# A change to a kernel

A Trainium2 kernel in Tile. Each change is traced through the code before it is run; then its result is given, and at the end why.

## The inputs

From the reference program:

~~~python
kernel_name = 'mk_macaron_d1_jaxref_r8_867f2d'
_drawn_inputs = setup_inputs
def setup_inputs(seed: int=0):
    np.random.seed(seed)
    _w = jnp.asarray
    def _L0_attn_setup():
        import jax, jax.numpy as jnp
        import numpy as np
        B, L, D = (2, 256, 128)
        H, HD = (16, 64)
        LD = 32
        key = jax.random.key(seed)
        ks = jax.random.split(key, 6)
        s = lambda fan_in: 1.0 / np.sqrt(fan_in)
        x_bld = jax.random.normal(ks[0], (B, L, D), dtype=jnp.float32)
        Wq = jax.random.normal(ks[1], (D, H, HD), dtype=jnp.float32) * s(D)
        Wkv_down = jax.random.normal(ks[2], (D, LD), dtype=jnp.float32) * s(D)
        Wk_up = jax.random.normal(ks[3], (LD, H, HD), dtype=jnp.float32) * s(LD)
        Wv_up = jax.random.normal(ks[4], (LD, H, HD), dtype=jnp.float32) * s(LD)
        Wout = jax.random.normal(ks[5], (H, HD, D), dtype=jnp.float32) * s(H * HD)
        return {'x_bld': x_bld, 'Wq': Wq, 'Wkv_down': Wkv_down, 'Wk_up': Wk_up, 'Wv_up': Wv_up, 'Wout': Wout}
    _L0_attn_in = _L0_attn_setup()
    def _L0_ffn_setup():
        import jax, jax.numpy as jnp
        import numpy as np
        INT4_QMAX = 7.0
        def simulate_quantize_int4(w):
            scale = jnp.max(jnp.abs(w)) / INT4_QMAX
            q = jnp.clip(jnp.round(w / scale), -8.0, 7.0)
            return q * scale
        key = jax.random.key(seed)
        k_x, k_w, k_bias, k_a, k_b = jax.random.split(key, 5)
        d_in, features, rank = (128, 128, 16)
        x = jax.random.normal(k_x, (4, 1024, d_in), dtype=jnp.float32)
        kernel = jax.random.normal(k_w, (d_in, features), dtype=jnp.float32)
        bias = jax.random.normal(k_bias, (features,), dtype=jnp.float32)
        a = jax.random.normal(k_a, (d_in, rank), dtype=jnp.float32) * (1.0 / np.sqrt(d_in))
        b = jax.random.normal(k_b, (rank, features), dtype=jnp.float32) * 0.01
        return {'x': x, 'kernel': kernel, 'bias': bias, 'a': a, 'b': b}
    _L0_ffn_in = _L0_ffn_setup()
    _d = {'L0_attn_x_bld': _L0_attn_in['x_bld'], 'L0_attn_Wq': _L0_attn_in['Wq'], 'L0_attn_Wkv_down': _L0_attn_in['Wkv_down'], 'L0_attn_Wk_up': _L0_attn_in['Wk_up'], 'L0_attn_Wv_up': _L0_attn_in['Wv_up'], 'L0_attn_Wout': _L0_attn_in['Wout'], 'L0_ffn_kernel': _L0_ffn_in['kernel'], 'L0_ffn_bias': _L0_ffn_in['bias'], 'L0_ffn_a': _L0_ffn_in['a'], 'L0_ffn_b': _L0_ffn_in['b']}
    _x0 = _d['L0_attn_x_bld']
    _d['L0_attn_x_bld'] = jax.random.normal(jax.random.fold_in(jax.random.key(seed), 1), (16, 512, 128), dtype=_x0.dtype)
    del _x0
    return _d
def setup_inputs(seed=0):
    import zlib
    import numpy as np
    out = dict(_drawn_inputs(seed))
    spreads = {}
    factors = {'L0_ffn_a': 8.0, 'L0_ffn_b': 8.0}
    for name, (base, spread) in spreads.items():
        noise = np.random.default_rng([zlib.crc32(name.encode()), seed]).standard_normal(out[name].shape)
        drawn = base * np.exp(spread * noise) if base else spread * noise
        out[name] = jnp.asarray(drawn.astype(out[name].dtype))
    for name, factor in factors.items():
        out[name] = (out[name] * factor).astype(out[name].dtype)
    return out
~~~

## The kernel

This version passes the check below. Parts that the changes do not touch are left out, as marked.

~~~python
import math
from collections import deque
from contextlib import ExitStack
import concourse.bass as bass
import concourse.tile as tile
from concourse import bass_isa, mybir
from concourse.bass import ts
from concourse.masks import make_causal_mask, make_identity
from concourse._compat import with_exitstack
F32 = mybir.dt.float32
BF16 = mybir.dt.bfloat16
AF = mybir.ActivationFunctionType
ALU = mybir.AluOpType
AX = mybir.AxisListType
PSUM = bass.MemoryType.PSUM
P = 128
EPS = 1e-5
MASK = -1e30
ROUND = 12582912.0
@with_exitstack
def macaron_kernel(
    ctx: ExitStack,
# ... lines 23 to 34 left out
):
    nc = tc.nc
    B, L, D = x.shape
    LD = wkv.shape[1]
    R = ffn_b.shape[0]
    HD = 64
    H = wq_t.shape[0] // HD
    NT = L // P
    NW = H * HD // P
    HG = P // LD
    NG = H // HG
    assert D == P and NT * P == L and L <= 512 and HG == 4 and H % HG == 0
    scale = HD**-0.5
    assert scale == 0.125
    const = ctx.enter_context(tc.tile_pool(name="const", bufs=1))
    small = ctx.enter_context(tc.tile_pool(name="small", bufs=6))
    io = ctx.enter_context(tc.tile_pool(name="io", bufs=3))
    act2 = ctx.enter_context(tc.tile_pool(name="act2", bufs=2))
    probs = ctx.enter_context(tc.tile_pool(name="probs", bufs=2))
    dram = ctx.enter_context(tc.tile_pool(name="dram", bufs=4, space=bass.MemoryType.DRAM))
    ps_t = ctx.enter_context(tc.tile_pool(name="ps_t", bufs=4, space=PSUM))
    ps_s = ctx.enter_context(tc.tile_pool(name="ps_s", bufs=2, space=PSUM))
    def bank(name):
        return ps_t.tile([P, 512], F32, tag="tx", name=name)
    def two_banks(name):
        return ps_s.tile([P, 2, 512], F32, tag="sx", name=name)
    between = deque()
    def take(name):
        return between.popleft()(name) if between else bank(name)
    ctx.enter_context(tc.manual_schedule())
    nc.scalar.preload_act_table_set("natural_log_exp_and_others")
    def load_x(b):
        x_sb = io.tile([P, NT, D], F32, tag="x", name=f"x_{b}")
        nc.sync.dma_start(x_sb, x[b].rearrange("(t p) d -> p t d", p=P))
        return x_sb
    def load_blocks(src, name):
        z = act2.tile([P, L // LD, LD], F32, tag=f"z_{name[0]}", name=f"z_{name}", bufs=2 if name[0] == "a" else 1)
        for j in range(HG):
            nc.sync.dma_start(
                z[ts(j, LD), :, :], src.rearrange("(n r) d -> r n d", r=LD)[:, :, ts(j, LD)]
            )
        return z
    xs, zs = {0: load_x(0)}, {0: None}
    w_sb = const.tile([P, D], F32, tag="w_sb", name="w_sb")
    nc.scalar.dma_start(w_sb, ffn_w)
    a_sb = const.tile([R, D], F32, tag="a_sb", name="a_sb")
    nc.scalar.dma_start(a_sb, ffn_a_t)
    b_sb = const.tile([R, D], F32, tag="b_sb", name="b_sb")
    nc.scalar.dma_start(b_sb, ffn_b)
    bias_sb = const.tile([P, D], F32, tag="bias_sb", name="bias_sb")
    nc.scalar.dma_start(bias_sb, ffn_bias.partition_broadcast(P))
    wkv_sb = const.tile([P, LD], F32, tag="wkv_sb", name="wkv_sb")
    nc.scalar.dma_start(wkv_sb, wkv)
    def load_heads(src, n, name):
        t = const.tile([P, NW, n], F32, tag=name, name=name)
        nc.sync.dma_start(t, src.rearrange("(t p) n -> p t n", p=P))
        return t
    wq_sb = load_heads(wq_t, D, "wq_sb")
    wk_sb = load_heads(wk_t, LD, "wk_sb")
    xs[1] = load_x(1)
    zs[1] = load_blocks(x[1], "a1")
    wv_sb = load_heads(wv_t, LD, "wv_sb")
    wo_sb = load_heads(wout, D, "wo_sb")
    ident = const.tile([P, P], F32, tag="ident", name="ident")
    make_identity(nc, ident)
    ones_f = const.tile([P, P], F32, tag="ones_f", name="ones_f")
    nc.vector.memset(ones_f, 1.0)
    terms = []
    for k in range(2):
        t3 = const.tile([P, NT, P], BF16, tag=f"terms{k}", name=f"terms{k}")
        nc.vector.memset(t3, 0.0)
        terms.append(t3)
    ones_u = const.tile([P, 2, P], BF16, tag="ones_u", name="ones_u")
    eps = const.tile([P, 1], F32, tag="eps", name="eps")
    nc.vector.memset(eps, EPS)
    centre = const.tile([P, P], F32, tag="centre", name="centre")
    nc.vector.tensor_scalar(centre, ident, -1.0 / D, None, ALU.add)
    ident_b = const.tile([P, P], BF16, tag="ident_b", name="ident_b")
    nc.vector.tensor_copy(ident_b, ident)
    eye_b = const.tile([P, LD], BF16, tag="eye_b", name="eye_b")
    for h in range(HG):
        rows = slice(h * LD, (h + 1) * LD)
        nc.vector.tensor_copy(eye_b[rows, :], ident[rows, ts(h, LD)])
    eye2_b = const.tile([P, 2, LD], BF16, tag="eye2_b", name="eye2_b")
    for k in range(2):
        nc.vector.tensor_copy(eye2_b[:, k, :], eye_b)
    for u in range(2):
        pick = const.tile([P, 1], F32, tag=f"pick{u}", name=f"pick{u}")
        nc.vector.tensor_reduce(pick, ident.rearrange("p (h c) -> p c h", c=LD)[:, 3 * u : 3 * u + 3, :], AX.XY, ALU.max)
        nc.vector.tensor_scalar(ones_u[:, u, :], ones_f, pick, None, ALU.mult)
    mask_w = const.tile([P, NT, P], BF16, tag="mask_w", name="mask_w")
    nc.gpsimd.memset(mask_w, 0.0)
    def masks():
        for h in range(HG):
            rows = slice(h * LD, (h + 1) * LD)
            nc.gpsimd.affine_select(
                mask_w[rows, :, :], mask_w[rows, :, :], pattern=[[-LD, NT], [1, P]],
                compare_op=ALU.is_ge, fill=MASK, base=0, channel_multiplier=-1,
            )
    def keep_clock(n):
        idle = bank("idle")
        for _ in range(n):
            nc.tensor.matmul(idle[:, :P], lhsT=ident, rhs=ident, start=True, stop=True)
    def split(v, n, name):
        c = const.tile([P, n], F32, tag=f"{name}_c", name=f"{name}_c")
        hi = const.tile([P, n], F32, tag=f"{name}_hi", name=f"{name}_hi")
        lo = const.tile([P, n], F32, tag=f"{name}_lo", name=f"{name}_lo")
        nc.vector.tensor_scalar(c, v, 4097.0, None, ALU.mult)
        nc.vector.tensor_tensor(hi, c, v, ALU.subtract)
        nc.vector.tensor_tensor(hi, c, hi, ALU.subtract)
        nc.vector.tensor_tensor(lo, v, hi, ALU.subtract)
        return hi, lo
    def divisor(den, name):
        rden = const.tile([P, 1], F32, tag=f"{name}_r", name=f"{name}_r")
        nc.vector.reciprocal(rden, den)
        nden = const.tile([P, 1], F32, tag=f"{name}_n", name=f"{name}_n")
        nc.vector.tensor_scalar(nden, den, -1.0, None, ALU.mult)
        return (rden, *split(nden, 1, f"{name}_sd"))
    def divide(num, den, n, name):
        rden, d_hi, d_lo = den
        q = const.tile([P, n], F32, tag=f"{name}_q", name=f"{name}_q")
        nc.vector.tensor_scalar(q, num, rden, None, ALU.mult)
        q_hi, q_lo = split(q, n, f"{name}_sq")
        rest = const.tile([P, n], F32, tag=f"{name}_e", name=f"{name}_e")
        nc.vector.scalar_tensor_tensor(rest, q_hi, d_hi, num, ALU.mult, ALU.add)
        nc.vector.scalar_tensor_tensor(rest, q_hi, d_lo, rest, ALU.mult, ALU.add)
        nc.vector.scalar_tensor_tensor(rest, q_lo, d_hi, rest, ALU.mult, ALU.add)
        nc.vector.scalar_tensor_tensor(rest, q_lo, d_lo, rest, ALU.mult, ALU.add)
        nc.vector.scalar_tensor_tensor(q, rest, rden, q, ALU.mult, ALU.add)
        return q
    seven = const.tile([P, 1], F32, tag="seven", name="seven")
    nc.vector.memset(seven, 7.0)
    seven = divisor(seven, "qs")
    w_eff = const.tile([P, D], F32, tag="w_eff", name="w_eff")
    def largest_of_rows():
        wmax = const.tile([P, 1], F32, tag="wmax", name="wmax")
        nc.vector.tensor_reduce(wmax, w_sb, AX.X, ALU.max, apply_absolute_value=True)
        return wmax
    def largest_weight(wmax):
        tp = take("wmax_t")
        nc.tensor.transpose(tp[:1, :P], wmax, ident)
        top = const.tile([1, 1], F32, tag="wtop", name="wtop")
        nc.vector.tensor_reduce(top, tp[:1, :P], AX.X, ALU.max)
        row = const.tile([1, P], F32, tag="wrow", name="wrow")
        nc.vector.tensor_scalar(row, ones_f[:1, :], top, None, ALU.mult)
        tp = take("wrow_t")
        nc.tensor.transpose(tp[:, :1], row, ident[:1, :1])
        wmax_all = const.tile([P, 1], F32, tag="wmax_all", name="wmax_all")
        nc.vector.tensor_copy(wmax_all, tp[:, :1])
        return wmax_all
    def quantised(qscale, ab):
        quant = divide(w_sb, divisor(qscale, "qw"), D, "qw")
        nc.vector.tensor_scalar(quant, quant, ROUND, -ROUND, ALU.add, ALU.add)
        nc.vector.tensor_scalar(quant, quant, 7.0, -8.0, ALU.min, ALU.max)
        nc.vector.tensor_scalar(quant, quant, qscale, None, ALU.mult)
        nc.vector.tensor_tensor(w_eff, ab[:, :D], quant, ALU.add)
        nc.vector.tensor_scalar(w_eff, w_eff, 0.5, None, ALU.mult)
    w_mid = const.tile([P, D], F32, tag="w_mid", name="w_mid")
    def centred():
        mid = take("w_mid_ps")
        nc.tensor.matmul(mid[:, :D], lhsT=centre, rhs=w_eff, start=True, stop=True)
        nc.vector.tensor_copy(w_mid, mid[:, :D])
    wqk = const.tile([P, NW, 2, LD], F32, tag="wqk", name="wqk")
    wqk_flat = wqk.rearrange("p t r c -> p (t r c)")
    wqk_raw = act2.tile([P, L], F32, tag="osb", name="wqk_raw", bufs=4)[:, : NW * 2 * LD].rearrange(
        "p (t r c) -> p t r c", r=2, c=LD)
    wqk_ps = two_banks("wqk_ps")
    def query_weights():
        for t in range(NW):
            for r in range(2):
                rows = slice(r * HD, (r + 1) * HD)
                nc.tensor.matmul(
                    wqk_ps[:, r, ts(t, LD)], lhsT=wq_sb[rows, t, :], rhs=wk_sb[rows, t, :],
                    start=True, stop=True,
                )
    def query_weights_out():
        for r in range(2):
            nc.scalar.activation(
                wqk_raw[:, :, r, :], wqk_ps[:, r, : NW * LD].rearrange("p (t c) -> p t c", c=LD), AF.Copy, scale=scale
            )
    def centred_query_weights():
        mid = bank("wqk_mid")
        product(mid, centre, wqk_raw.rearrange("p t r c -> p (t r c)"))
        nc.scalar.copy(wqk_flat, mid)
    wvo = const.tile([P, NG, D], F32, tag="wvo", name="wvo")
    def value_weights():
        for r in range(2):
            rows = slice(r * HD, (r + 1) * HD)
            acc = take(f"wvo_ps{r}")
            for g in range(NG):
                for j in range(r, HG, 2):
                    nc.tensor.matmul(
                        acc[ts(j, LD), ts(g, D)], lhsT=wv_sb[rows, (g * HG + j) // 2, :],
                        rhs=wo_sb[rows, (g * HG + j) // 2, :], start=True, stop=True,
                    )
            for j in range(r, HG, 2):
                nc.vector.tensor_copy(
                    wvo[ts(j, LD), :, :], acc[ts(j, LD), : NG * D].rearrange("p (g d) -> p g d", d=D)
                )
            yield
    wkv4 = const.tile([P, HG, LD], F32, tag="wkv4", name="wkv4")
    wkv4_flat = wkv4.rearrange("p j c -> p (j c)")
    def latent_weights():
        mid = bank("wkv_mid")[:, :LD]
        nc.tensor.matmul(mid, lhsT=centre, rhs=wkv_sb, start=True, stop=True)
        nc.scalar.copy(wkv4, mid.unsqueeze(1).to_broadcast([P, HG, LD]))
    bias_bc = bias_sb.unsqueeze(1).to_broadcast([P, NT, D])
    COLUMNS = {"c": 0, "b": NT, "a": 2 * NT}
    def ln_tile(name):
        return {
            "name": name,
            "stats": small.tile([P, 3 * NT, nc.vector.BN_STATS_DIM], F32, tag="stats", name=f"st_{name}", bufs=4),
            "mv": small.tile([P, 3 * NT, 2], F32, tag="mv", name=f"mv_{name}", bufs=4),
            "y": small.tile([P, 3 * NT], F32, tag="y", name=f"y_{name}", bufs=4),
            "e": small.tile([P, 3 * NT], F32, tag="e", name=f"e_{name}", bufs=4),
            "r": small.tile([P, 3 * NT], F32, tag="r", name=f"r_{name}", bufs=4),
        }
    def ln_stats(src, ln, what, blocks):
        c = COLUMNS[what]
        for t in blocks:
            nc.vector.bn_stats(ln["stats"][:, c + t, :], src[:, t, :])
        for t in blocks:
            nc.vector.bn_aggr(ln["mv"][:, c + t, :], ln["stats"][:, c + t, :])
    def columns(ln, whats):
        c = [COLUMNS[w] for w in whats]
        cols = slice(min(c), max(c) + NT)
        return [ln[k][:, cols] for k in ("y", "e", "r")] + [ln["mv"][:, cols, 1]]
    def ln_rstd(ln, whats):
        y, _, _, var = columns(ln, whats)
        nc.scalar.activation(y, var, AF.Ln, bias=eps)
        nc.scalar.activation(y, y, AF.Exp, scale=-0.5)
    def ln_newton(ln, whats):
        y, e, r, var = columns(ln, whats)
        nc.vector.scalar_tensor_tensor(e, var, EPS, y, ALU.add, ALU.mult)
        nc.vector.scalar_tensor_tensor(e, e, -0.5, y, ALU.mult, ALU.mult)
        nc.vector.scalar_tensor_tensor(r, e, 1.5, y, ALU.add, ALU.mult)
    def rstd(ln, what, t):
        return ln["r"][:, COLUMNS[what] + t : COLUMNS[what] + t + 1]
    def ln_scale(src, name, ln):
        xn = act2.tile([P, NT, D], F32, tag="xn", name=f"xn_{name}")
        for t in range(NT):
            nc.scalar.activation(xn[:, t, :], src[:, t, :], AF.Copy, scale=rstd(ln, "b", t))
        return xn
    def by_way_of_dram(src, name):
        there = dram.tile([L, D], F32, tag=f"blocks_{name[0]}", name=f"blocks_{name}", bufs=2)
        nc.sync.dma_start(there.rearrange("(t p) d -> p t d", p=P), src)
        return load_blocks(there, name)
    def turn_blocks(z, name, tag):
        xt = act2.tile([P, L], F32, tag=tag, name=f"{tag}_{name}")
        nc.vector.transpose(xt, z.rearrange("p n c -> p (n c)"))
        return xt
    def turn(src, name, tag):
        tp = take(f"tp_{name}")
        for t in range(NT):
            nc.tensor.transpose(tp[:, ts(t, P)], src[:, t, :], ident)
        xt = act2.tile([P, L], F32, tag=tag, name=f"{tag}_{name}")
        nc.scalar.copy(xt, tp[:, :L])
        return xt
    def with_bias(src, name, engine):
        xb = act2.tile([P, NT, D], F32, tag="xb", name=f"xb_{name}")
        engine.tensor_tensor(xb, src, bias_bc, ALU.add)
        return xb
    def product(dst, w, mv, start=True, stop=True):
        for h in range(HG):
            nc.tensor.matmul(
                dst[ts(h, LD), :], lhsT=w[:, ts(h, LD)], rhs=mv, start=start, stop=stop, skip_group_check=True
            )
    def ffn(xt, ln, xb, name, tag, bufs):
        fp = take(f"fp_{name}").rearrange("p (t d) -> p t d", d=D)
        for t in range(NT):
            product(fp[:, t, :], xt[:, ts(t, P)], w_mid)
        dst = io.tile([P, NT, D], F32, tag=tag, name=f"{tag}_{name}", bufs=bufs)
        for t in range(NT):
            nc.vector.scalar_tensor_tensor(
                dst[:, t, :], fp[:, t, :], rstd(ln, name[0], t), xb[:, t, :], ALU.mult, ALU.add
            )
        return dst
    lns = {}
    def ln_of(what, b):
        w = b + {"c": 2, "b": -2, "a": -3}[what]
        if w not in lns:
            lns[w] = ln_tile(f"w{w}")
        return lns[w]
    def normalised(w):
        whats = [k for k, b in (("c", w - 2), ("b", w + 2), ("a", w + 3)) if 0 <= b < (B - 2 if k == "c" else B)]
        if not whats:
            return
        ln_rstd(lns[w], whats)
        yield
        ln_newton(lns[w], whats)
        yield
    def front(b, st):
        x_sb, z = xs.pop(b), zs.pop(b)
        na, nb = f"a{b}", f"b{b}"
        la = ln_of("a", b) if b > 2 else early["a", b]
        lb = ln_of("b", b) if b > 1 else early["b", b]
        if 0 < b < B - 1:
            xs[b + 1] = load_x(b + 1)
            zs[b + 1] = load_blocks(x[b + 1], f"a{b + 1}")
        ln_stats(x_sb, la, "a", (0, 1))
        yield
        ln_stats(x_sb, la, "a", (2, 3))
        yield
        if b == 0:
            xt = turn(x_sb, na, "xt_a")
            yield
        xb = with_bias(x_sb, na, nc.gpsimd if b > 1 else nc.vector)
        yield
        if b:
            xt = turn_blocks(z, na, "xt_a")
            yield
        x1 = st["x1"] = ffn(xt, la, xb, na, "x1", 5)
        yield
        ln_stats(x1, lb, "b", (0, 1))
        yield
        ln_stats(x1, lb, "b", (2, 3))
        yield
        xn = ln_scale(x1, nb, lb)
        if b:
            z = by_way_of_dram(xn, nb)
        yield
        xnt = turn_blocks(z, nb, "xnt_b") if b else turn(xn, nb, "xnt_b")
        yield
        mp = take(f"kt_ps_{b}")
        product(mp[:, :L], wkv4_flat, xnt)
        kt = st["kt"] = act2.tile([P, L], F32, tag="kt", name=f"kt_{b}", bufs=3)
        nc.vector.tensor_copy(kt, mp[:, :L])
        def query(g):
            mp = take(f"qt_ps_{b}_{g}")
            product(mp, wqk_flat[:, ts(g, P)], xnt)
            if g % 2 == 0:
                st["qt", g] = act2.tile([P, 2, L], F32, tag="qt", name=f"qt_{b}_{g}", bufs=4)
            nc.scalar.copy(st["qt", g - g % 2][:, g % 2, :], mp)
        yield
        query(0)
        yield
        query(1)
        yield
        query(2)
        yield
        query(3)
        yield
        mp = take(f"lat_ps_{b}")[:, : NT * LD].rearrange("p (t c) -> p t c", c=LD)
        for t in range(NT):
            nc.tensor.transpose(mp[:, t, :], kt[:LD, ts(t, P)], ident[:LD, :LD])
        lat = st["lat"] = act2.tile([P, NT, LD], F32, tag="lat", name=f"lat_{b}", bufs=3)
        nc.vector.tensor_copy(lat, mp)
        yield
    FRONT_STEPS = (-31, -30.5, -28, -21, -19.25, -16, -16, -13, -9, -3.25, -2, -1, 3, 4, 5.75)
    SECOND_STEPS = (-9.5, -8.5, -7, -4, -3.25, -2, -1, 3, 4, 5.75)
    THIRD_STEPS = (-18.5, -18.5, -18, -17.5, -17.25, -16, -16) + FRONT_STEPS[7:]
    FOURTH_STEPS = (-27, -26, -25) + FRONT_STEPS[3:]
    TAIL_STEPS = (1.75, 2.5, 2.75, 3.5, 7, 7, 7.75)
    NORMALISED_STEPS = (5, 6)
    def tail(b, st, late=False):
        x2 = io.tile([P, NT, D], F32, tag="x2", name=f"x2_{b}")
        nm = f"c{b}"
        ln = ln_tile(nm) if late else ln_of("c", b)
        for half in (0, 1):
            yp = take(f"yp_{b}_{half}")[:, : 2 * D]
            for t in (0, 1):
                for g in range(NG):
                    product(yp[:, ts(t, D)], st["ot"][:, g, ts(2 * half + t, P)], wvo[:, g, :],
                            t == 0 and g == 0, g == NG - 1)
            nc.vector.tensor_tensor(
                x2[:, ts(half, 2), :], yp.rearrange("p (t d) -> p t d", d=D), st["x1"][:, ts(half, 2), :], ALU.add
            )
            if half and not late:
                z = by_way_of_dram(x2, nm)
            yield
            ln_stats(x2, ln, "c", (2 * half, 2 * half + 1))
            yield
        if late:
            xt = turn(x2, nm, "xt_c")
            yield
            ln_rstd(ln, "c")
            yield
            ln_newton(ln, "c")
        xb = with_bias(x2, nm, nc.gpsimd)
        yield
        if not late:
            xt = turn_blocks(z, nm, "xt_c")
            yield
        x3 = ffn(xt, ln, xb, nm, "x3", 3)
        nc.sync.dma_start(out[b].rearrange("(t p) d -> p t d", p=P), x3)
        yield
    STEP = ((0, 0), (1, 0), (2, 0), (1, 1), (0, 1))
    T_BLOCKS = (((0, 0, 512, 0),), ((3, 384, 128, 0), (1, 128, 384, P)))
    def s_parts(sc, st, g, kind, u, pair, masks_last):
# ... lines 424 to 426 left out
        for s in range(NT):
            for k in range(2):
                rows = ts(2 * pair + k, LD)
                small_.append((diag[:, k, :, ts(s, LD)], mask_w[rows, s, :],
                               eye2_b[rows, : diag.shape[2], :], not masks_last and s == 0, masks_last))
        for i, v, col in (((3, u, 0),), ((2, u, 0), (0, u, 384)), ((1, 0, 0), (1, 1, 256)))[kind]:
            n = (i + 1) * P
            for k in range(2):
                rows = ts(2 * pair + k, LD)
                large.append((sc[:, k, col : col + n], st["qt", g][rows, v, ts(i, P)], st["kt"][rows, :n],
                              masks_last and len(large) < 2, not masks_last))
        return large + small_ if masks_last else small_ + large
    def t_parts(sc, st, g, kind, u, pair, maxima_last=False):
        first = not maxima_last
        small_, large = [], []
        for k in range(2):
            h = 2 * pair + k
            rows = ts(h, LD)
            tx = sc[k]
            if kind < 2:
                for n_, (j, q0, n, col) in enumerate(T_BLOCKS[kind]):
                    small_.append((tx[:, col : col + n], ones_u[h * LD : h * LD + 6, u, :],
                                   st["rows", g][h * LD : h * LD + 6, q0 : q0 + n],
                                   first and n_ == 0, maxima_last))
                    large.append((tx[:, col : col + n], st["kt"][rows, ts(j, P)],
                                  st["qt", g][rows, u, q0 : q0 + n], maxima_last and n_ == 0, first))
            else:
                both = tx.rearrange("p (b u n) -> p u b n", b=2, u=2)
# ... lines 455 to 466 left out
    def probabilities(st, g, kind):
        if ("pt", kind, g) not in st:
            st["pt", kind, g] = probs.tile(
                [P, 4, HG, P], F32, tag=f"pt{kind}", name=f"pt{kind}_{st['b']}_{g}", bufs=1 if kind == 2 else 2
            )
        return st["pt", kind, g]
    def merge(*streams):
        at = [0.0] * len(streams)
        streams = [deque(seq) for seq in streams]
        while any(streams):
            k = min((k for k in range(len(streams)) if streams[k]), key=lambda k: at[k])
            for _ in range(2):
                dst, w, mv, first, last = streams[k].popleft()
                nc.tensor.matmul(dst, lhsT=w, rhs=mv, start=first, stop=last, skip_group_check=True)
            at[k] += math.prod(mv.shape[1:]) * (1 if mv.dtype == BF16 else 4)
    def find_maxima(sx, st, g, kind, u, pair):
        if ("nmax", g) not in st:
            st["nmax", g] = small.tile([P, NT, HG, 2], F32, tag="nmax", name=f"nmax_{st['b']}_{g}")
# ... lines 485 to 495 left out
    def exponentials(tx, st, g, kind, u, pair):
        pt = probabilities(st, g + (u if kind < 2 else 0), kind)
        if isinstance(tx, list):
            for k in range(2):
                nc.scalar.activation(
                    pt[:, :, 2 * pair + k, :], tx[k].rearrange("p (b n) -> p b n", n=P), AF.Exp
                )
        else:
            nc.scalar.activation(
                pt[:, :, ts(pair, 2), :].rearrange("p b k n -> p k b n"),
                tx.rearrange("p k (b n) -> p k b n", n=P), AF.Exp,
            )
    def zeros(st, g, kind, u, heads=slice(0, 4)):
        pt = st["pt", kind, g + (u if kind < 2 else 0)]
        diag = pt[:, : (1 if kind == 0 else 2), heads].rearrange("p b k n -> p (b k) n")
        nc.gpsimd.affine_select(
            diag, diag, pattern=[[0, diag.shape[1]], [1, P]], compare_op=ALU.is_ge,
            fill=0.0, base=0, channel_multiplier=-1,
        )
    def burst(n, s_at, t_at):
# ... lines 516 to 534 left out
        if t_at:
            zeros(*t_at, *t_kind)
    def late_burst(t_at, i, apart=True):
        t_kind = STEP[i]
        name = f"tx_late{i}"
        tt = [[bank(name), bank(name)] if apart else two_banks(name), two_banks(name)]
        merge(*(t_parts([tt[k][:, j, :] for j in range(2)] if k or not apart else tt[k], *t_at, *t_kind, k)
                for k in range(2)))
        for k in range(2):
            exponentials(tt[k], *t_at, *t_kind, k)
            if i == 4:
                zeros(*t_at, *t_kind, ts(k, 2))
        if i < 4:
            zeros(*t_at, *t_kind)
    def maxima(st, g):
        t3 = terms[g // 2 % 2].rearrange("p i (h c) -> p (i h) c", c=LD)
        left = st["nmax", g].rearrange("p i h u -> p (i h) u")
        term = [t3[:, :, r : r + 4 : 3] for r in range(3)]
        rests = [small.tile([P, NT * HG, 2], F32, tag=f"rest{r}", name=f"rest{r}_{st['b']}_{g}") for r in range(2)]
        nc.gpsimd.tensor_copy(term[0], left)
        nc.gpsimd.tensor_tensor(rests[0], left, term[0], ALU.subtract)
        nc.gpsimd.tensor_copy(term[1], rests[0])
        nc.gpsimd.tensor_tensor(rests[1], rests[0], term[1], ALU.subtract)
        nc.gpsimd.tensor_copy(term[2], rests[1])
    def maxima_t(st, g):
        tp = take(f"mt_{st['b']}_{g}")
        for i in range(NT):
            product(tp[:, ts(i, P)], terms[g // 2 % 2][:, i, :], ident_b)
        rows = st["rows", g] = act2.tile([P, L], BF16, tag="rows", name=f"rows_{st['b']}_{g}", bufs=2)
        nc.scalar.copy(rows, tp)
    def add_01(st, g, k):
        if k == 0:
            st["b01", g] = probs.tile([P, 3, HG, P], F32, tag="b01", name=f"b01_{st['b']}_{g}")
        flat = [t.rearrange("p b k n -> p (b k n)")[:, ts(k, 6 * P)] for t in (
            st["b01", g], st["pt", 0, g][:, 1:], st["pt", 1, g][:, 1:])]
        nc.gpsimd.tensor_tensor(*flat, ALU.add)
    def add_2(st, g, u):
        b01 = st["b01", g + u][:, 1]
        nc.gpsimd.tensor_tensor(b01, b01, st["pt", 2, g][:, u], ALU.add)
    def add_23(st, g, u):
        both = st["b23", g + u] = probs.tile([P, HG, P], F32, tag="b23", name=f"b23_{st['b']}_{g + u}")
        nc.gpsimd.tensor_tensor(both, st["pt", 2, g][:, 2 + u], st["pt", 1, g + u][:, 0], ALU.add)
    def blocks(dst, w, tile_, start=False):
        for h in range(HG):
            mv = tile_[:, :, h, :]
            nc.tensor.matmul(
                dst[ts(h, LD), :].rearrange("p (b n) -> p b n", n=P), lhsT=w[h] if isinstance(w, list) else w,
                rhs=mv, start=start, stop=True, skip_group_check=True,
            )
    def of_group(st, g, u):
        return st["pt", 2, g].rearrange("p (b u) k n -> p u b k n", u=2)[:, u]
    def values(st, g, u, o_ps=None):
        keep, o_ps = o_ps is not None, o_ps or take(f"o_{st['b']}_{g + u}")
        p0, p1, lat = st["pt", 0, g + u], st["pt", 1, g + u], st["lat"]
        blocks(o_ps, lat[:, 0, :], p0, start=True)
        blocks(o_ps[:, P:], lat[:, 1, :], p1[:, 1:])
        blocks(o_ps[:, 256:], lat[:, 2, :], of_group(st, g, u))
        blocks(o_ps[:, 384:], lat[:, 3, :], p1[:, :1])
        if not keep:
            st["osb", g + u] = act2.tile([P, L], F32, tag="osb", name=f"osb_{st['b']}_{g + u}", bufs=4)
            nc.scalar.copy(st["osb", g + u], o_ps)
    def sum_products(st, g, u, s_ps):
        g1, w = g + u, ones_f[:, :LD]
        blocks(s_ps[:, :P], w, st["pt", 0, g1][:, :1], start=True)
        blocks(s_ps[:, P:], w, st["b01", g1])
        blocks(s_ps[:, 384:], w, st["b23", g1].unsqueeze(1))
    def sums(st, g, u):
        b, g1 = st["b"], g + u
        s_ps = take(f"s_{b}_{g1}")
        sum_products(st, g, u, s_ps)
        ssb = act2.tile([P, L], F32, tag="ssb", name=f"ssb_{b}_{g1}", bufs=3)
        nc.scalar.copy(ssb, s_ps)
        sums_d = dram.tile([HG, L], F32, tag="sums", name=f"sums_{b}_{g1}")
        for h in range(HG):
            nc.sync.dma_start(sums_d[h : h + 1], ssb[h * LD : h * LD + 1, :])
        st["sums", g1] = small.tile([P, HG * L // P], F32, tag="sum", name=f"sum_{b}_{g1}")
        nc.sync.dma_start(st["sums", g1], sums_d.rearrange("h n -> (h n)").rearrange("(p n) -> p n", p=P))
    def late_outputs(st, g, u, half, bank, keys_0):
        p0, p1 = st["pt", 0, g + u], st["pt", 1, g + u]
        if keys_0:
            parts = [(p0[:, 2 * half : 2 * half + 2], 0, 0)]
        elif half == 0:
            parts = [(p1[:, 1:2], 1, P)]
        else:
            parts = [(p1[:, 2:], 1, 0), (of_group(st, g, u), 2, 0), (p1[:, :1], 3, P)]
        for col in (256, 0):
            for n_, (tile_, j, q) in enumerate(parts):
                blocks(bank[:, col + q : col + q + P * tile_.shape[1]], ones_f[:, :LD] if col else st["lat"][:, j, :],
                       tile_, start=not keys_0 and col > 0 and n_ == 0)
    def divided(dst, out_, sums_):
        rec = act2.tile([P, L], F32, tag="ssb", name="late", bufs=3)[:, : dst.shape[1]]
        nc.vector.reciprocal(rec, sums_)
        nc.vector.tensor_tensor(dst, out_, rec, ALU.mult)
    def turned(st):
        if "ot" not in st:
            st["ot"] = act2.tile([P, NG, L], F32, tag="ot", name=f"ot_{st['b']}")
        return st["ot"]
    def reciprocals(st, g):
        rec = small.tile([P, HG * L // P], F32, tag="rec", name=f"rec_{st['b']}_{g}")
        nc.vector.reciprocal(rec, st["sums", g])
        recs = dram.tile([HG, L], F32, tag="recs", name=f"recs_{st['b']}_{g}")
        nc.sync.dma_start(recs.rearrange("h n -> (h n)").rearrange("(p n) -> p n", p=P), rec)
        rb = st["rb", g] = act2.tile([P, L], F32, tag="rb", name=f"rb_{st['b']}_{g}", bufs=3)
        for h in range(HG):
            nc.sync.dma_start(rb[ts(h, LD), :], recs[h : h + 1, :].partition_broadcast(LD))
    def normalise(st, g):
        nc.gpsimd.tensor_tensor(turned(st)[:, g, :], st["osb", g], st["rb", g], ALU.mult)
    def last_tail(st, yp):
        b = st["b"]
        x2 = io.tile([P, NT, D], F32, tag="x2", name=f"x2_{b}")
        ln = ln_tile(f"c{b}")
        tps = [bank(f"tp_c{b}") for _ in range(2)]
        xt = act2.tile([P, NT, P], F32, tag="xt_c", name=f"xt_c_c{b}")
        fp = bank(f"fp_c{b}").rearrange("p (t d) -> p t d", d=D)
        for u in range(2):
            nc.vector.tensor_tensor(
                x2[:, ts(u, 2), :], yp[u][:, : 2 * D].rearrange("p (t d) -> p t d", d=D), st["x1"][:, ts(u, 2), :], ALU.add
            )
            for t in (2 * u, 2 * u + 1):
                nc.tensor.transpose(tps[u][:, ts(t % 2, P)], x2[:, t, :], ident)
            nc.scalar.copy(xt[:, ts(u, 2), :], tps[u][:, : 2 * P].rearrange("p (t n) -> p t n", n=P))
        ln_stats(x2, ln, "c", range(NT))
        ln_rstd(ln, "c")
        xb = act2.tile([P, NT, D], F32, tag="xb", name=f"xb_c{b}")
        nc.vector.tensor_tensor(xb, x2, bias_bc, ALU.add)
        ln_newton(ln, "c")
        x3 = io.tile([P, NT, D], F32, tag="x3", name=f"x3_c{b}")
        for t in range(NT):
            nc.tensor.matmul(fp[:, t, :], lhsT=xt[:, t, :], rhs=w_mid, start=True, stop=True)
        for u in range(2):
            for t in (2 * u, 2 * u + 1):
                nc.vector.scalar_tensor_tensor(
                    x3[:, t, :], fp[:, t, :], rstd(ln, "c", t), xb[:, t, :], ALU.mult, ALU.add
                )
            queue = nc.scalar if u else nc.sync
            queue.dma_start(out[b].rearrange("(t p) d -> p t d", p=P)[:, ts(u, 2), :], x3[:, ts(u, 2), :])
    states = [{"b": b} for b in range(B)]
    groups = [(states[b], g) for b in range(B) for g in range(0, NG, 2)]
    N = len(groups)
    STEPS = len(STEP)
    LAG = STEPS + 1
    early = {("a", 0): ln_tile("a0"), ("b", 0): ln_tile("b0"), ("a", 1): ln_tile("a1"), ("b", 1): ln_tile("b1")}
    early["a", 2] = early["b", 1]
    first, second = front(0, states[0]), front(1, states[1])
    masks()
    wmax = largest_of_rows()
    next(first)
    next(first)
    ln_rstd(early["a", 0], "a")
    keep_clock(6)
    wmax_all = largest_weight(wmax)
    qscale = divide(wmax_all, seven, 1, "qs")
    next(first)
    query_weights()
    query_weights_out()
    latent_weights()
    centred_query_weights()
    nc.vector.tensor_scalar(bias_sb, bias_sb, 0.5, None, ALU.mult)
    ab = take("ab")
    nc.tensor.matmul(ab[:, :D], lhsT=a_sb, rhs=b_sb, start=True, stop=True)
    quantised(qscale, ab)
    keep_clock(4)
    centred()
    ln_newton(early["a", 0], "a")
    next(first)
    next(first)
    next(first)
    next(first)
    ln_rstd(early["b", 0], "b")
    next(second)
    next(second)
    ln_newton(early["b", 0], "b")
    ln_rstd(early["a", 1], "a")
    keep_clock(14)
    next(first)
    next(second)
    next(second)
    next(first)
    next(first)
    next(first)
    ln_newton(early["a", 1], "a")
    next(second)
    def at(n, lag=0):
        slot = (n - lag) // STEPS
        return groups[slot] if 0 <= slot < N else None
    WINDOW = NG // 2 * STEPS
    todo = {}
    def plan(gen, base, steps):
        for x in steps:
            todo.setdefault(base + x, []).append(gen)
    def parts(when):
        gens = todo.pop(when, ())
        for gen in gens:
            next(gen)
        return bool(gens)
    def second_normalised():
        ln_rstd(early["b", 1], "ba")
        yield
        ln_newton(early["b", 1], "ba")
        yield
    plan(first, 0, (0, 3, 4, 5.75))
    plan(second, WINDOW, SECOND_STEPS)
    plan(second_normalised(), 0, (1.75, 2))
    for w in range(B):
        plan(normalised(w), w * WINDOW, NORMALISED_STEPS)
    for b in range(2, B):
        plan(front(b, states[b]), b * WINDOW, {2: THIRD_STEPS, 3: FOURTH_STEPS}.get(b, FRONT_STEPS))
    for b in range(B - 2):
        plan(tail(b, states[b]), (b + 2) * WINDOW, TAIL_STEPS)
    late_tail = tail(B - 2, states[B - 2], True)
    plan(value_weights(), 0, (12, 13))
    def due(n, k, lag=LAG):
        at_ = at(n, lag + k)
        return at_ if at_ and (n - lag - k) % STEPS == 0 else None
    def turn_maxima(n):
        if due(n, STEPS, 0):
            maxima_t(*due(n, STEPS, 0))
# ... lines 752 to 764 left out
    for n in range(N * STEPS):
# ... lines 766 to 770 left out
        if n >= LAG:
            between.extend((bank, bank, lambda name: two_banks(name)[:, 0, :]))
        parts(n - 0.25)
        for u in range(2):
# ... lines 775 to 779 left out
        if not parts(n) and n < LAG:
            keep_clock(4)
        for u in range(2):
            if due(n, 6 + 2 * u):
# ... lines 784 to 787 left out
    (st, g), (_, gp), (st_p, g_p) = groups[N - 1], groups[N - 2], groups[N - 3]
# ... lines 789 to 798 left out
    sums(st, gp, 1)
    next(late_tail)
    ready_work(n + 3)
    late_burst((st, g), 2)
    reciprocals(st, gp)
    next(late_tail)
    next(late_tail)
    ready_work(n + 4)
# ... lines 807 to 820 left out
    def project(g_, blocks_):
        for t in blocks_:
            product(yp[t // 2][:, ts(t % 2, P)], st["ot"][:, g_, ts(t, P)], wvo[:, g_, :],
                    g_ == 0 and t % 2 == 0, g_ == NG - 1)
# ... lines 825 to 842 left out
):
# ... lines 844 to 846 left out
    def heads_first(w):
        w = np.asarray(w)
        return w.reshape(w.shape[0], -1).T
    wout = np.asarray(L0_attn_Wout)
    bias = np.asarray(L0_ffn_bias)
# ... lines 852 to 865 left out
    for name, a in ins.items():
        a = np.ascontiguousarray(a)
        arrays[f"in_{name}_dram"] = a
        args.append(
            nc.dram_tensor(f"in_{name}_dram", a.shape, mybir.dt.from_np(a.dtype), kind="ExternalInput").ap()
        )
    shape = arrays["in_x_dram"].shape
    args.append(nc.dram_tensor("out_0_dram", shape, F32, kind="ExternalOutput").ap())
# ... lines 874 to 878 left out
~~~

## The check

Each version is built for the chip and then run in the instruction-level simulator with its race detector on. The run must end, and the outputs must be finite and agree with the reference within bounds. A version can fail by a data race, a semaphore race, a deadlock, NaN or inf, wrong values, a read of memory that it has not written, or a refusal by the build. The simulator fills memory that was never written with NaN and refuses most reads of bytes that still belong to an earlier tile. Tile gives a tile its slot at its first write; tiles of one tag take their slots in the order in which the code first writes them, while other ready work may be reordered; a deadlock over slots is found when the kernel is built.

## Change 1, to the kernel above

~~~diff
--- before.py
+++ after.py
@@ -102,26 +102,29 @@
     terms = []
     for k in range(2):
         t3 = const.tile([P, NT, P], BF16, tag=f"terms{k}", name=f"terms{k}")
-        nc.vector.memset(t3, 0.0)
+        nc.gpsimd.memset(t3, 0.0)
         terms.append(t3)
     ones_u = const.tile([P, 2, P], BF16, tag="ones_u", name="ones_u")
     eps = const.tile([P, 1], F32, tag="eps", name="eps")
     nc.vector.memset(eps, EPS)
     centre = const.tile([P, P], F32, tag="centre", name="centre")
-    nc.vector.tensor_scalar(centre, ident, -1.0 / D, None, ALU.add)
+    nc.gpsimd.tensor_scalar(centre, ident, -1.0 / D, None, ALU.add)
     ident_b = const.tile([P, P], BF16, tag="ident_b", name="ident_b")
-    nc.vector.tensor_copy(ident_b, ident)
+    nc.gpsimd.tensor_copy(ident_b, ident)
     eye_b = const.tile([P, LD], BF16, tag="eye_b", name="eye_b")
     for h in range(HG):
         rows = slice(h * LD, (h + 1) * LD)
-        nc.vector.tensor_copy(eye_b[rows, :], ident[rows, ts(h, LD)])
+        nc.gpsimd.tensor_copy(eye_b[rows, :], ident[rows, ts(h, LD)])
     eye2_b = const.tile([P, 2, LD], BF16, tag="eye2_b", name="eye2_b")
     for k in range(2):
-        nc.vector.tensor_copy(eye2_b[:, k, :], eye_b)
-    for u in range(2):
-        pick = const.tile([P, 1], F32, tag=f"pick{u}", name=f"pick{u}")
-        nc.vector.tensor_reduce(pick, ident.rearrange("p (h c) -> p c h", c=LD)[:, 3 * u : 3 * u + 3, :], AX.XY, ALU.max)
-        nc.vector.tensor_scalar(ones_u[:, u, :], ones_f, pick, None, ALU.mult)
+        nc.gpsimd.tensor_copy(eye2_b[:, k, :], eye_b)
+    def picks():
+        for u in range(2):
+            pick = const.tile([P, 1], F32, tag=f"pick{u}", name=f"pick{u}")
+            nc.vector.tensor_reduce(
+                pick, ident.rearrange("p (h c) -> p c h", c=LD)[:, 3 * u : 3 * u + 3, :], AX.XY, ALU.max
+            )
+            nc.vector.tensor_scalar(ones_u[:, u, :], ones_f, pick, None, ALU.mult)
     mask_w = const.tile([P, NT, P], BF16, tag="mask_w", name="mask_w")
     nc.gpsimd.memset(mask_w, 0.0)
     def masks():
@@ -264,7 +267,8 @@
         nc.scalar.activation(y, var, AF.Ln, bias=eps)
         nc.scalar.activation(y, y, AF.Exp, scale=-0.5)
     def ln_newton(ln, whats):
-        y, e, r, var = columns(ln, whats)
+        newton_step(*columns(ln, whats))
+    def newton_step(y, e, r, var):
         nc.vector.scalar_tensor_tensor(e, var, EPS, y, ALU.add, ALU.mult)
         nc.vector.scalar_tensor_tensor(e, e, -0.5, y, ALU.mult, ALU.mult)
         nc.vector.scalar_tensor_tensor(r, e, 1.5, y, ALU.add, ALU.mult)
@@ -323,26 +327,88 @@
         yield
         ln_newton(lns[w], whats)
         yield
+    def first_front(st):
+        la, lb, x_sb, x_t = early["a", 0], early["b", 0], xs.pop(0), st["xt"]
+        xb = with_bias(x_sb, "a0", nc.gpsimd)
+        x1 = st["x1"] = io.tile([P, NT, D], F32, tag="x1", name="x1_a0", bufs=5)
+        xn = act2.tile([P, NT, D], F32, tag="xn", name="xn_b0")
+        xnt = act2.tile([P, L], F32, tag="xnt_b", name="xnt_b_b0")
+        kt = st["kt"] = act2.tile([P, L], F32, tag="kt", name="kt_0", bufs=3)
+        q0 = st["qt", 0] = act2.tile([P, 2, L], F32, tag="qt", name="qt_0_0", bufs=4)
+        cols = [slice(COLUMNS["b"] + 2 * u, COLUMNS["b"] + 2 * u + 2) for u in range(2)]
+        fp = [bank("fp_a0").rearrange("p (t d) -> p t d", d=D) for _ in range(2)]
+        for t in range(NT):
+            product(fp[t // 2][:, t % 2, :], x_t[:, ts(t, P)], w_mid)
+        def rest(u):
+            for t in (2 * u, 2 * u + 1):
+                nc.vector.scalar_tensor_tensor(
+                    x1[:, t, :], fp[u][:, t % 2, :], rstd(la, "a", t), xb[:, t, :], ALU.mult, ALU.add
+                )
+            ln_stats(x1, lb, "b", (2 * u, 2 * u + 1))
+            y, var = lb["y"][:, cols[u]], lb["mv"][:, cols[u], 1]
+            nc.scalar.activation(y, var, AF.Ln, bias=eps)
+            nc.scalar.activation(y, y, AF.Exp, scale=-0.5)
+        def newton(u):
+            newton_step(*(lb[k][:, cols[u]] for k in ("y", "e", "r")), lb["mv"][:, cols[u], 1])
+            for t in (2 * u, 2 * u + 1):
+                nc.scalar.activation(xn[:, t, :], x1[:, t, :], AF.Copy, scale=rstd(lb, "b", t))
+        def turned_half(u):
+            tp = bank("tp_b0")
+            for t in range(2):
+                nc.tensor.transpose(tp[:, ts(t, P)], xn[:, 2 * u + t, :], ident)
+            nc.scalar.copy(xnt[:, ts(u, 256)], tp[:, :256])
+        def keys(u):
+            mp = take("kt_ps_0")[:, :256]
+            product(mp, wkv4_flat, xnt[:, ts(u, 256)])
+            nc.vector.tensor_copy(kt[:, ts(u, 256)], mp)
+            mp = take("qt_ps_0_0")[:, :256]
+            product(mp, wqk_flat[:, :P], xnt[:, ts(u, 256)])
+            nc.scalar.copy(q0[:, 0, ts(u, 256)], mp)
+        rest(0)
+        rest(1)
+        yield
+        newton(0)
+        keep_clock(8)
+        turned_half(0)
+        newton(1)
+        yield
+        keep_clock(2)
+        keys(0)
+        turned_half(1)
+        yield
+        keys(1)
+        yield
+        yield from queries(0, st, xnt, 1)
+    def queries(b, st, xnt, first):
+        for g in range(first, NG):
+            mp = take(f"qt_ps_{b}_{g}")
+            product(mp, wqk_flat[:, ts(g, P)], xnt)
+            if g % 2 == 0:
+                st["qt", g] = act2.tile([P, 2, L], F32, tag="qt", name=f"qt_{b}_{g}", bufs=4)
+            nc.scalar.copy(st["qt", g - g % 2][:, g % 2, :], mp)
+            yield
+        mp = take(f"lat_ps_{b}")[:, : NT * LD].rearrange("p (t c) -> p t c", c=LD)
+        for t in range(NT):
+            nc.tensor.transpose(mp[:, t, :], st["kt"][:LD, ts(t, P)], ident[:LD, :LD])
+        lat = st["lat"] = act2.tile([P, NT, LD], F32, tag="lat", name=f"lat_{b}", bufs=3)
+        nc.vector.tensor_copy(lat, mp)
+        yield
     def front(b, st):
         x_sb, z = xs.pop(b), zs.pop(b)
         na, nb = f"a{b}", f"b{b}"
         la = ln_of("a", b) if b > 2 else early["a", b]
         lb = ln_of("b", b) if b > 1 else early["b", b]
-        if 0 < b < B - 1:
+        if b < B - 1:
             xs[b + 1] = load_x(b + 1)
             zs[b + 1] = load_blocks(x[b + 1], f"a{b + 1}")
         ln_stats(x_sb, la, "a", (0, 1))
         yield
         ln_stats(x_sb, la, "a", (2, 3))
         yield
-        if b == 0:
-            xt = turn(x_sb, na, "xt_a")
-            yield
-        xb = with_bias(x_sb, na, nc.gpsimd if b > 1 else nc.vector)
-        yield
-        if b:
-            xt = turn_blocks(z, na, "xt_a")
-            yield
+        xb = with_bias(x_sb, na, nc.gpsimd)
+        yield
+        xt = turn_blocks(z, na, "xt_a")
+        yield
         x1 = st["x1"] = ffn(xt, la, xb, na, "x1", 5)
         yield
         ln_stats(x1, lb, "b", (0, 1))
@@ -350,40 +416,21 @@
         ln_stats(x1, lb, "b", (2, 3))
         yield
         xn = ln_scale(x1, nb, lb)
-        if b:
+        if b > 1:
             z = by_way_of_dram(xn, nb)
         yield
-        xnt = turn_blocks(z, nb, "xnt_b") if b else turn(xn, nb, "xnt_b")
+        xnt = turn_blocks(z, nb, "xnt_b") if b > 1 else turn(xn, nb, "xnt_b")
         yield
         mp = take(f"kt_ps_{b}")
         product(mp[:, :L], wkv4_flat, xnt)
         kt = st["kt"] = act2.tile([P, L], F32, tag="kt", name=f"kt_{b}", bufs=3)
         nc.vector.tensor_copy(kt, mp[:, :L])
-        def query(g):
-            mp = take(f"qt_ps_{b}_{g}")
-            product(mp, wqk_flat[:, ts(g, P)], xnt)
-            if g % 2 == 0:
-                st["qt", g] = act2.tile([P, 2, L], F32, tag="qt", name=f"qt_{b}_{g}", bufs=4)
-            nc.scalar.copy(st["qt", g - g % 2][:, g % 2, :], mp)
-        yield
-        query(0)
-        yield
-        query(1)
-        yield
-        query(2)
-        yield
-        query(3)
-        yield
-        mp = take(f"lat_ps_{b}")[:, : NT * LD].rearrange("p (t c) -> p t c", c=LD)
-        for t in range(NT):
-            nc.tensor.transpose(mp[:, t, :], kt[:LD, ts(t, P)], ident[:LD, :LD])
-        lat = st["lat"] = act2.tile([P, NT, LD], F32, tag="lat", name=f"lat_{b}", bufs=3)
-        nc.vector.tensor_copy(lat, mp)
-        yield
+        yield
+        yield from queries(b, st, xnt, 0)
     FRONT_STEPS = (-31, -30.5, -28, -21, -19.25, -16, -16, -13, -9, -3.25, -2, -1, 3, 4, 5.75)
-    SECOND_STEPS = (-9.5, -8.5, -7, -4, -3.25, -2, -1, 3, 4, 5.75)
-    THIRD_STEPS = (-18.5, -18.5, -18, -17.5, -17.25, -16, -16) + FRONT_STEPS[7:]
-    FOURTH_STEPS = (-27, -26, -25) + FRONT_STEPS[3:]
+    SECOND_STEPS = (-5, -3.25, -2.25, -2, -1, 3, 4, 5.75)
+    THIRD_STEPS = (-16, -16, -15, -14, -12.25, -12, -11.5, -9, -5) + FRONT_STEPS[9:]
+    FOURTH_STEPS = (-22, -21.5, -20.5, -20) + FRONT_STEPS[4:]
     TAIL_STEPS = (1.75, 2.5, 2.75, 3.5, 7, 7, 7.75)
     NORMALISED_STEPS = (5, 6)
     def tail(b, st, late=False):
@@ -675,44 +722,38 @@
     LAG = STEPS + 1
     early = {("a", 0): ln_tile("a0"), ("b", 0): ln_tile("b0"), ("a", 1): ln_tile("a1"), ("b", 1): ln_tile("b1")}
     early["a", 2] = early["b", 1]
-    first, second = front(0, states[0]), front(1, states[1])
+    first, second = first_front(states[0]), front(1, states[1])
     masks()
     wmax = largest_of_rows()
-    next(first)
-    next(first)
+    ln_stats(xs[0], early["a", 0], "a", range(NT))
     ln_rstd(early["a", 0], "a")
-    keep_clock(6)
+    keep_clock(4)
     wmax_all = largest_weight(wmax)
     qscale = divide(wmax_all, seven, 1, "qs")
-    next(first)
+    ab = bank("ab")
+    nc.tensor.matmul(ab[:, :D], lhsT=a_sb, rhs=b_sb, start=True, stop=True)
+    states[0]["xt"] = turn(xs[0], "a0", "xt_a")
     query_weights()
     query_weights_out()
+    nc.gpsimd.tensor_scalar(bias_sb, bias_sb, 0.5, None, ALU.mult)
+    quantised(qscale, ab)
+    ln_newton(early["a", 0], "a")
     latent_weights()
     centred_query_weights()
-    nc.vector.tensor_scalar(bias_sb, bias_sb, 0.5, None, ALU.mult)
-    ab = take("ab")
-    nc.tensor.matmul(ab[:, :D], lhsT=a_sb, rhs=b_sb, start=True, stop=True)
-    quantised(qscale, ab)
-    keep_clock(4)
     centred()
-    ln_newton(early["a", 0], "a")
     next(first)
-    next(first)
-    next(first)
-    next(first)
-    ln_rstd(early["b", 0], "b")
-    next(second)
-    next(second)
-    ln_newton(early["b", 0], "b")
-    ln_rstd(early["a", 1], "a")
-    keep_clock(14)
     next(first)
     next(second)
     next(second)
-    next(first)
+    ln_rstd(early["a", 1], "a")
+    next(second)
     next(first)
     next(first)
     ln_newton(early["a", 1], "a")
+    next(second)
+    next(second)
+    picks()
+    next(second)
     next(second)
     def at(n, lag=0):
         slot = (n - lag) // STEPS
@@ -734,9 +775,9 @@
         yield
     plan(first, 0, (0, 3, 4, 5.75))
     plan(second, WINDOW, SECOND_STEPS)
-    plan(second_normalised(), 0, (1.75, 2))
+    plan(second_normalised(), 0, (4, 5))
     for w in range(B):
-        plan(normalised(w), w * WINDOW, NORMALISED_STEPS)
+        plan(normalised(w), w * WINDOW, NORMALISED_STEPS if w else (9, 10))
     for b in range(2, B):
         plan(front(b, states[b]), b * WINDOW, {2: THIRD_STEPS, 3: FOURTH_STEPS}.get(b, FRONT_STEPS))
     for b in range(B - 2):
~~~

### Trace

1. Hunks in order.
   - Constants: the memset of `terms`, and `centre`, `ident_b`, `eye_b` and `eye2_b`, move to `nc.gpsimd`. `pick`/`ones_u` move into `picks()`.
   - `ln_newton` now delegates to `newton_step`.
   - New `first_front` uses tags x1, xn, xnt_b, kt, qt, xb and PSUM tag tx. New `queries` takes over the query and latent steps.
   - `front` loses its `b == 0` branches, and block 1 now turns `xn` on the tensor engine.
   - SECOND_STEPS, THIRD_STEPS and FOURTH_STEPS change.
   - The setup sequence is reordered. `second_normalised` moves from (1.75, 2) to (4, 5), and `normalised(0)` moves to (9, 10).

2. Constants on gpsimd. All operands are SBUF: `ident`, `centre`, `ident_b`, `eye_b`, `eye2_b`, `terms`. The Trainium skill bars GpSimd from PSUM, and none of these is PSUM. `with_bias` on gpsimd reads `x_sb` and `bias_bc`, also SBUF. The scaling of `bias_sb` precedes the first `next(first)`, which calls `with_bias`, so the bias is already halved. This is legal.

3. Is `ones_u` written before its first use? Its reader is `t_parts`, reached through the main loop, and `picks()` is called in setup before that loop. That closes it.

4. `first_front` yields: after `rest(1)`; after `newton(1)`; after `turned_half(1)`; after `keys(1)`; after queries 1, 2 and 3; after lat. That is 8. Setup advances it twice, then twice more, making 4. The plan `(0, 3, 4, 5.75)` takes the other 4. The counts agree.
   - `queries(0, st, xnt, 1)` at g = 1 writes `st["qt", 0][:, 1, :]`, whose tile is the `q0` allocated inside `first_front`. At g = 2 it makes a new tile. Both names exist.

5. `rest(u)` reads `rstd(la, "a", t)`. `ln_newton(early["a", 0], "a")` runs before the first `next(first)`, and `ln_rstd` and `ln_stats` run before that.
   - `newton(u)` uses columns 4+2u and 5+2u of b0's y, e, r and mv. `rest(u)` has written y and mv for them.
   - Tile b0 is therefore in order.

6. PSUM in `first_front`: two `fp` banks, then `tp_b0`, then banks from `take`, all on tag tx with 4 buffers. Both `fp` banks are last read in `rest`, before the later requests. `ab` is held across `turn`, but the intervening users release their banks on their copies. No cycle shows here.

7. `front` for b ≥ 1 yields: stats (0,1), stats (2,3), xb, xt, ffn, b-stats (0,1), b-stats (2,3), ln_scale, turn, kt, four queries, lat. That is 15. Setup calls `next(second)` seven times: two, one, two, then two after `picks()`. It stops after b-stats (2,3). SECOND_STEPS has 8 entries, so the total matches.
   - The ffn is call 5. `ln_newton(early["a", 1], "a")` precedes call 4, so its rstd is written.
   - THIRD_STEPS has 9 + 6 = 15 entries and FOURTH_STEPS 4 + 11 = 15. The counts agree.

8. Planned times in real numbers. H = 1024/64 = 16, so NG = 4, and WINDOW = 4//2 * 5 = 10.
   - `second`: base 10 with (-5, -3.25, -2.25, -2, -1, 3, 4, 5.75) gives 5, 6.75, 7.75, 8, 9, 13, 14, 15.75. Its resume at 5 is `xn = ln_scale(x1, nb, lb)`.
   - `front(2)`: base 20 with (-16, -16, -15, -14, -12.25, ...) gives 4, 4, 5, 6, 7.75, ... The two resumes at 4 are its `ln_stats(x_sb, la, "a", ...)` calls.
   - `second_normalised()`: 4 is `ln_rstd(early["b", 1], "ba")` and 5 is `ln_newton(early["b", 1], "ba")`.
   - Three generators therefore meet at equal keys 4 and 5.

9. Which goes first at an equal key? `todo.setdefault(base + x, []).append(gen)` keeps call order, and `for gen in gens: next(gen)` runs it in that order. The plan calls run as `first`, `second`, `second_normalised()`, the `normalised(w)` loop, then the `front(b)` loop.
   - todo[4] = [first, second_normalised, front(2), front(2)].
   - todo[5] = [second, second_normalised, front(2)]. The keys 10 + (-5) and 0 + 5 are the same number, so they share one list.

10. Key 4 traced. `ln_rstd` with "ba" takes `cols = slice(4, 12)`: b columns 4–7 and a columns 8–11. The b part of `early["b", 1]["mv"]` was filled in setup by calls 6 and 7 of `second`.
    - Who fills a columns 8–11? `early["a", 2] = early["b", 1]`, so `front(2)` does, through `ln_stats(x_sb, la, "a", ...)`. Its first resume comes two entries later in the same list.
    - `nc.scalar.activation(y, var, AF.Ln, bias=eps)` thus reads four mv columns that nothing has written. The tiles a0, b0, a1 and b1 are the first four of a tag with four buffers, so no earlier tile's data lies there either.

11. Could dependency tracking repair this? A read can only be ordered behind writes issued before it in the code. The later `ln_stats` becomes a write after a read. The kernel also enters `manual_schedule`, and the order comes from the Python list, so nothing puts the statistics first.

12. Key 5 traced. `second` resumes first: `ln_scale` reads `rstd(lb, "b", t)`, which is `early["b", 1]["r"][:, 4 + t : 5 + t]`. The only writer of that r tile is `newton_step` from `second_normalised`, the next entry of the same list.
    - The whole `r` tile has had no write by then, and a tile gets its slot only at its first write. The scale operand of all four `AF.Copy` activations is unwritten.
    - The old times kept the order: `second` reached b-stats (2,3) at 1.5, `ln_rstd` came at 1.75, `ln_newton` at 2 and `ln_scale` at 3.

13. Does an unseen line change this? The omitted loop lines decide at which fractional times besides the printed `parts(n - 0.25)` `parts` is called, but `parts(n)` is printed and pops keys 4 and 5 whole. The order inside each list is fixed by printed lines.

14. Remaining places.
    - `normalised(0)` at 9 and 10 reads tile w0, filled by `front(2)` b-stats at 8 and 8.5 (and by a3 from FOURTH_STEPS, base 30, at 8 and 8.5). `front(2)`'s ln_scale is at 11. That order holds.
    - z_b is no longer used by block 1, which is harmless.

15. Weighing. Two faults are certain on every schedule: at time 4 the statistics of block 2 are read before they are written, and at time 5 the `r` tile of block 1 is read before its first write. Both are reads of never-written memory. Whatever reports them, the root is that read; were it only seen downstream, NaN would spread through `xn`, keys and queries. The forecast is failure by a read of unwritten memory, with NaN as the alternative label.

Verdict before the run: it reads memory that it has not written, or goes out of bounds (chance of passing: 3 in 100).

### Result

The version read memory that it had not written, or went out of bounds.

~~~text
RuntimeError: Attempt to read data for sbuf tensor mv_b1_172 (id: 57) accessed memory that's partially uninitialized
~~~

## Trying a fix

Step 10 found it: `mv_b1_172` is the `mv` tile of `early["b", 1]`, partially uninitialized in the block 2 columns 8 to 11. Step 12's unwritten `r` needs the same cure: both resumes of `second_normalised()` between keys 4 and 5.

~~~diff
--- before.py
+++ after.py
@@ -776,5 +776,5 @@
     plan(first, 0, (0, 3, 4, 5.75))
     plan(second, WINDOW, SECOND_STEPS)
-    plan(second_normalised(), 0, (4, 5))
+    plan(second_normalised(), 0, (4.75, 4.75))
     for w in range(B):
         plan(normalised(w), w * WINDOW, NORMALISED_STEPS if w else (9, 10))
~~~

The printed `parts(n - 0.25)` pops key 4.75 at n = 5 and resumes the generator twice, first `ln_rstd`, then `ln_newton`. Block 2's statistics at key 4 precede it, `ln_scale` at key 5 and the ffn at 7.75 follow. No tile or bank is added, and keys 4 and 5 stay occupied, so `keep_clock` is unchanged. The remaining risk is a later fault hidden by the first, in the moved steps of blocks 2 and 3. Chance of passing: 80 in 100.

The patched version passed the check.

The run confirms that two resumes at key 4.75 cure both reads; the patched version was not run on a chip. It does not test either resume's move alone. Given up is the one-step gap between `ln_rstd` and `ln_newton`, now issued back to back. The order of the `plan` calls is another place: planning `second_normalised()` after the `front(b)` loop, and `second` after that, orders keys 4 and 5 as well; this was not run.

## Why change 1 failed

The rule here, for these activations, is that a read needs an earlier write of the same bytes, in the order in which the code issues them. Before the change, block 2's two statistics resumes fell at 20 - 18.5 = 1.5, ahead of `ln_rstd` at 1.75.

By the code a chip would be harmed (not run): arbitrary bytes would reach block 2's `ffn` and block 1's `ln_scale`.

The trace in hindsight. Step 10 decided it, resting on the list order of step 9. Its "two entries later" is a miscount: in step 9's list the first `front(2)` entry comes directly after `second_normalised`, and only the second comes two later. The conclusion is unaffected.

Step 6 is false in its list: "two `fp` banks, then `tp_b0`". `newton(0)` is followed by `keep_clock(8)`, which takes the `idle` bank first, and `keep_clock(2)` takes another before `keys(0)`. With 4 buffers on tx, its "No cycle shows here" was not traced through them; the patched version, with the same code there, builds and passes.

Step 12's fault, at key 5, did not show in the message. The patched version does not have it, since `ln_newton` now runs at key 4.75. No run showed that fault by itself.

Step 11's claim about `manual_schedule` is a guess about the builder; the result agrees with it.

To carry over. When generator steps are rescheduled by numeric keys, put the writes and reads of each tile in order by key, and at a key shared by several generators by the order of their `plan` calls. Check that at each read all the columns read are already written, also where the tile is shared under two names.
